# A change to a kernel

A Trainium2 kernel in raw Bass. Each change is traced through the code before it is run; then its result is given, and at the end why.

## The inputs

From the reference program:

~~~python
kernel_name = 'mk_conv_seq_d2_conv_nchw128_r2_b4e403'
~~~

The reference program's inputs, by name, type and shape:

~~~text
x: float32 [16, 64, 64, 64]
L0_conv_w1: float32 [64, 64, 3, 3]
L0_conv_b1: float32 [64]
L0_conv_w2: float32 [64, 64, 3, 3]
L0_conv_b2: float32 [64]
L1_conv_qkv_w: float32 [192, 64]
L1_conv_o1_w: float32 [64, 64]
L1_conv_o2_w: float32 [64, 64]
L1_conv_kln_w: float32 [8, 1, 8]
L1_conv_kln_b: float32 [8, 1, 8]
L1_conv_vln_w: float32 [8, 1, 8]
L1_conv_vln_b: float32 [8, 1, 8]
~~~

## The kernel

This version passes the check below. Parts that the changes do not touch are left out, as marked.

~~~python
import concourse.bass as bass
from concourse import mybir
from contextlib import ExitStack
F32 = mybir.dt.float32
F32R = mybir.dt.float32r
ALU = mybir.AluOpType
ACT = mybir.ActivationFunctionType
AX = mybir.AxisListType
IMAGES, CH, ROWS, COLS = 16, 64, 64, 64
P = 2 * CH
PAIRS = IMAGES // 2
GROUPS = ROWS // 2
SKEWED = GROUPS + 1
PIX = GROUPS * COLS
STEPS = 3
H_STEP = 1.0 / 3.0
K = 3
PADDED = COLS + 2
BANK = 512
HEADS, HD = 8, 8
KV = 2 * CH
LN_EPS = 1e-5
ONE = CH + 1
BLOCKS = PIX // P
PER_BANK = BANK // (2 * KV)
PROJ = BLOCKS // PER_BANK
PX_BANK = 2 * PER_BANK
TAILS = PIX // BANK
SIZES = ((7, 7, 7, 6, 6), (8, 8, 8, 8))
SLOTS = [(k, k % 2, (k // 2) % 2, k // 4) for k in range(4 * STEPS)]
CHUNKS = [(slot, img, conv, step, sum(SIZES[conv][:n]), size)
          for slot, img, conv, step in SLOTS for n, size in enumerate(SIZES[conv])]
NC = len(CHUNKS)
SLOT_END = [sum(c[0] <= slot for c in CHUNKS) for slot in range(len(SLOTS))]
CONV_BANKS = 3
RING = 4
assert NC % CONV_BANKS == 0
X_SPLIT = {46: (0, 0), 47: (0, 1), 48: (1, 0), 49: (1, 1)}
PROJECT, DEVIATION, INVERT, NORMALISE, OUTER, FOLD, UP, DOWN = (
    "project", "deviation", "invert", "normalise", "outer", "fold", "up", "down")
def steps(kind, img, *numbers):
    return [(kind, img, k) for k in numbers]
EARLY = {50: steps(PROJECT, 0, 0, 1, 2),
# ... lines 44 to 46 left out
LATE = {n: [] for n in range(NC)}
# ... lines 48 to 61 left out
for _img, _at in ((0, 17), (1, 22)):
    for _c in range(TAILS):
        LATE[_at + _c] += steps(UP, _img, _c)
    for _c in range(TAILS):
        LATE[_at + 1 + _c] += steps(DOWN, _img, _c)
EARLY_LAST = {50: steps(PROJECT, 0, 0, 1, 2, 3),
              51: steps(PROJECT, 0, 4, 5, 6, 7) + steps(DEVIATION, 0, 0, 1),
              52: steps(INVERT, 0, 0, 1) + steps(NORMALISE, 0, 0, 1),
              53: steps(NORMALISE, 0, 2, 3, 4, 5, 6, 7) + steps(OUTER, 0, 0, 1, 2, 3, 4, 5)}
LAST = (steps(OUTER, 0, 6, 7)
        + steps(PROJECT, 1, 0) + steps(FOLD, 0, 0) + steps(PROJECT, 1, 1) + steps(FOLD, 0, 1)
        + steps(PROJECT, 1, 2) + steps(FOLD, 0, 2) + steps(PROJECT, 1, 3) + steps(FOLD, 0, 3)
        + steps(DEVIATION, 1, 0) + steps(PROJECT, 1, 4) + steps(INVERT, 1, 0) + steps(PROJECT, 1, 5)
        + steps(NORMALISE, 1, 0, 1) + steps(PROJECT, 1, 6) + steps(NORMALISE, 1, 2) + steps(PROJECT, 1, 7)
        + steps(DEVIATION, 1, 1) + steps(NORMALISE, 1, 3) + steps(INVERT, 1, 1) + steps(NORMALISE, 1, 4, 5, 6, 7)
        + steps(UP, 0, 0) + steps(OUTER, 1, *range(PROJ))
        + steps(FOLD, 1, 0) + steps(UP, 0, 1) + steps(FOLD, 1, 1) + steps(DOWN, 0, 0) + steps(FOLD, 1, 2)
        + steps(UP, 0, 2) + steps(FOLD, 1, 3) + steps(DOWN, 0, 1) + steps(UP, 0, 3) + steps(DOWN, 0, 2)
        + steps(UP, 1, 0) + steps(DOWN, 0, 3) + steps(UP, 1, 1) + steps(DOWN, 1, 0) + steps(UP, 1, 2)
        + steps(DOWN, 1, 1) + steps(UP, 1, 3) + steps(DOWN, 1, 2, 3))
def ring_uses(early, late):
    return [s for part in (early, late) for s in sum(part.values(), []) if s[0] in (PROJECT, UP, DOWN)]
RING_USES = ring_uses(EARLY, LATE)
RING_LAST = ring_uses(EARLY_LAST, {0: LAST})
assert sorted(RING_USES) == sorted(RING_LAST)
assert len(RING_USES) % RING == 0
def i_is(i, value):
    return isinstance(i, int) and i == value
def conv_attention_kernel(nc, x, w1, b1, w2, b2, qkv_w, o1_w, o2_w, kln_w, kln_b, vln_w, vln_b, out):
# ... lines 91 to 93 left out
    with ctx:
        def sb(name, shape, dt=F32):
            return ctx.enter_context(nc.sbuf_tensor(name, shape, dt))
        def sem(name):
            return ctx.enter_context(nc.semaphore(name))
        def pair_of(name, shape, dt=F32):
            return [sb(f"{name}{k}", shape, dt) for k in range(2)]
        x_in = pair_of("x_in", [P, GROUPS, COLS])
        x_res = pair_of("x_res", [P, GROUPS, COLS])
        x_hi = pair_of("x_hi", [P, GROUPS + 2, PADDED], F32R)
        x_lo = pair_of("x_lo", [P, GROUPS + 2, PADDED], F32R)
        t_hi = pair_of("t_hi", [P, SKEWED, PADDED], F32R)
        t_lo = pair_of("t_lo", [P, SKEWED, PADDED], F32R)
        drain = [sb(f"drain{k}", [P, BANK]) for k in range(CONV_BANKS)]
        f = pair_of("f", [P, PIX])
        f_hi = pair_of("f_hi", [P, PIX], F32R)
        f_lo = pair_of("f_lo", [P, PIX], F32R)
        kv = sb("kv", [P, BLOCKS * 2 * 2, ONE])
        squares = pair_of("squares", [P, BANK])
        variance = sb("variance", [P, PROJ, BANK // HD])
        rstd = sb("rstd", [P, PROJ, BANK // HD])
        g = pair_of("g", [P, BANK])
        g_hi = pair_of("g_hi", [P, BANK], F32R)
        g_lo = pair_of("g_lo", [P, BANK], F32R)
        y = [sb(f"y{k}", [P, BANK]) for k in range(4)]
        w_hi = sb("w_hi", [P, 2 * 2 * K, P], F32R)
# ... lines 120 to 126 left out
        b1_col = sb("b1_col", [P, 1])
# ... lines 128 to 151 left out
        banks = [ctx.enter_context(nc.psum_tensor(f"bank{k}", [P, BANK], F32)) for k in range(8)]
        conv_ps = banks[0:CONV_BANKS]
        ring_ps = banks[CONV_BANKS:CONV_BANKS + RING]
        small_ps = banks[7]
        outer_ps = small_ps[0:ONE, 0:ONE]
# ... lines 157 to 172 left out
        drained = sem("drained")
        edge_cleared = sem("edge_cleared")
        residual_added = sem("residual_added")
        final_relu = sem("final_relu")
        hi_written = sem("hi_written")
# ... lines 178 to 180 left out
        x_split = sem("x_split")
        proj_ready = sem("proj_ready")
        proj_taken = sem("proj_taken")
        squares_summed = sem("squares_summed")
        std_ready = sem("std_ready")
        std_eps = sem("std_eps")
        rstd_ready = sem("rstd_ready")
        normalised = sem("normalised")
        small_ready = sem("small_ready")
        gw_hi_written = sem("gw_hi_written")
        small_taken = sem("small_taken")
        up_ready = sem("up_ready")
        gelu_done = sem("gelu_done")
        g_hi_written = sem("g_hi_written")
        g_split = sem("g_split")
        down_ready = sem("down_ready")
        down_added = sem("down_added")
        y_ready = sem("y_ready")
        stored = [sem(f"stored{k}") for k in range(4)]
        def w_ps(xx):
            return ring_ps[xx][:, 0:2 * P].rearrange("p (s o) -> p s o", s=2)
        block = ctx.enter_context(nc.Block())
        REST_DMAS = 3 + 3 + 4
        TAPS_AT, TRANSPOSE_AT, SPLIT_AT = {0: 1, 5: 2}, {1: 1, 6: 2}, {2: 1, 8: 2}
        @block.sync
        def _(sp):
            def load_half(i, k, half):
                groups = slice(16 * half, 16 * half + 16)
                for p in range(2):
                    sp.dma_start(x_in[k][CH * p:CH * p + CH, groups, :], x_v[i, k, p][:, groups, :]
                                 ).then_inc(x_loaded[k][half], 16)
            for half in range(2):
                load_half(0, 0, half)
            for p in range(2):
                sp.dma_start(b1_col[CH * p:CH * p + CH, :], b1.rearrange("(c a) -> c a", a=1)).then_inc(biases_in, 16)
                sp.dma_start(b2_col[CH * p:CH * p + CH, :], b2.rearrange("(c a) -> c a", a=1)).then_inc(biases_in, 16)
            for half in range(2):
# ... lines 218 to 220 left out
            for t, rows in enumerate((q_w[0:CH, :], kv_rows[0:CH, :], kv_rows[CH:P, :])):
                sp.dma_start(rows, qkv_v[t]).then_inc(rest_in, 16)
            sp.dma_start(o1_rows, o1_w).then_inc(rest_in, 16)
            for r in range(2):
                sp.dma_start(o_rows[:, r, :], o2_w).then_inc(rest_in, 16)
            for k, (w, b, mat) in enumerate(((kln_w, kln_b, k_affine), (vln_w, vln_b, v_affine))):
                sp.dma_start(ln_cols[:, k:k + 1], w.rearrange("h a d -> (h d) a")).then_inc(rest_in, 16)
                sp.dma_start(mat[CH:ONE, :], b.rearrange("h a d -> a (h d)")).then_inc(rest_in, 16)
            for k in range(4):
                sp.sem_inc(stored[k], 32)
            def load(i, k):
                sp.wait_ge(conv_out, i * NC + SLOT_END[2 + k])
                for half in range(2):
                    load_half(i + 1, k, half)
            def store(a, k, c):
                sp.wait_ge(y_ready, a * 2 * TAILS + k * TAILS + c + 1)
                for p in range(2):
                    sp.dma_start(out_v[a, k, p][:, c * 8:c * 8 + 8, :],
                                 y[c][CH * p:CH * p + CH, :].rearrange("c (j w) -> c j w", w=COLS)
                                 ).then_inc(stored[c], 16)
            def iteration(i, loads, stores):
                if loads:
                    load(i, 0)
                    load(i, 1)
                if stores:
                    for k in range(2):
                        for c in range(TAILS):
                            store(i - 1, k, c)
# ... lines 249 to 256 left out
        def _(pool):
# ... lines 258 to 261 left out
            for k in range(2):
                for t in (t_hi, t_lo):
                    nc.gpsimd.memset(t[k][:, :, 0:PADDED:PADDED - 1].bitcast(F32), 0.0).then_inc(consts_made, 1)
            nc.gpsimd.memset(kv[:, :, CH:ONE], 1.0).then_inc(consts_made, 1)
            nc.gpsimd.memset(head_mask[:, :, :], 1.0 / (ROWS * COLS)).then_inc(zeroed, 1)
            pool.wait_ge(zeroed, 2)
            nc.gpsimd.affine_select(out=head_mask[:, :, :], in_=head_mask[:, :, :], compare_op=ALU.is_ge, fill=0.0,
                                    base=0, pattern=[[-HD, HEADS], [0, HD]], channel_multiplier=1).then_inc(zeroed, 1)
            pool.wait_ge(zeroed, 3)
            nc.gpsimd.affine_select(out=head_mask[:, :, :], in_=head_mask[:, :, :], compare_op=ALU.is_ge, fill=0.0,
# ... lines 272 to 274 left out
        def _(act):
            act.dma_start(w_raw[0], w1.rearrange("o c y x -> o (c y x)")).then_inc(w_in[0], 16)
            def split_x_hi(i, k, half):
                groups = slice(16 * half, 16 * half + 16)
                inner = slice(16 * half + 1, 16 * half + 17)
                act.wait_ge(x_loaded[k][half], 32 * (i + 1))
                nc.scalar.activation(x_hi[k][:, inner, 1:COLS + 1], x_in[k][:, groups, :], ACT.Copy
                                     ).then_inc(x_hi_split, 1)
            def split_w_hi(k):
                act.wait_ge(transposed, k + 1)
                for xx in range(K):
                    at = k * 2 * K + xx
                    nc.scalar.activation(w_hi[:, at:at + K + 1:K, :], w_ps(xx), ACT.Copy).then_inc(w_hi_written, 1)
            split_w_hi(0)
            for half in range(2):
                split_x_hi(0, 0, half)
            act.wait_ge(biases_in, 16 * 4)
            def set_up(n):
                if n == 0:
                    for half in range(2):
                        split_x_hi(0, 1, half)
                if SPLIT_AT.get(n) == 1:
                    split_w_hi(1)
            def drain_conv(i, n):
                slot, img, conv, step, g0, size = CHUNKS[n]
                act.wait_ge(conv_ready, i * NC + n + 1)
                if not (i_is(i, 0) and n < CONV_BANKS):
                    act.wait_ge(conv_out, i * NC + n - CONV_BANKS + 1)
                to, at = drain[n % CONV_BANKS][:, 0:size * COLS], conv_ps[n % CONV_BANKS][:, 0:size * COLS]
                if conv == 0:
                    nc.scalar.activation(to, at, ACT.Relu, bias=b1_col[:, :]).then_inc(drained, 1)
                else:
                    nc.scalar.activation(to, at, ACT.Identity, bias=b2_third[:, :], scale=H_STEP).then_inc(drained, 1)
            def attention(a, todo, uses):
                for s in todo:
                    kind, img, k = s
                    if kind == PROJECT:
                        done = a * 2 * PROJ + img * PROJ + k
                        act.wait_ge(proj_ready, done + 1)
                        if img and k == 0:
                            act.wait_ge(small_ready, a * 10 + 1)
                        ps = ring_ps[uses.index(s) % RING]
                        nc.scalar.activation(kv[:, 2 * PX_BANK * k:2 * PX_BANK * (k + 1), 0:CH],
                                             ps[:, :].rearrange("p (g c) -> p g c", c=CH), ACT.Copy)
                        if img or k >= 2:
                            act.wait_ge(squares_summed, done - 1)
                        nc.scalar.activation(squares[k % 2][:, :], ps[:, :], ACT.Square).then_inc(proj_taken, 1)
                    elif kind == DEVIATION:
                        act.wait_ge(squares_summed, a * 2 * PROJ + img * PROJ + (k + 1) * PROJ // 2)
                        half = slice(k * PROJ // 2, (k + 1) * PROJ // 2)
                        nc.scalar.activation(rstd[:, half, :], variance[:, half, :], ACT.Sqrt,
                                             scale=1.0 / (HD - 1)).then_inc(std_ready, 1)
                    elif kind == UP:
                        done = a * 2 * TAILS + img * TAILS + k
                        act.wait_ge(up_ready, done + 1)
                        if img or k >= 2:
                            act.wait_ge(g_split, done - 1)
                        nc.scalar.activation(g[k % 2][:, :], ring_ps[uses.index(s) % RING][:, :], ACT.Gelu).then_inc(gelu_done, 1)
                    elif kind == DOWN:
                        act.wait_ge(down_added, a * 2 * TAILS + img * TAILS + k + 1)
                        nc.scalar.activation(y[k][:, :], y[k][:, :], ACT.Gelu).then_inc(y_ready, 1)
            def iteration(i, attends, splits, first=False):
                for n in range(NC):
                    drain_conv(i, n)
                    if first:
                        set_up(n)
                    if attends:
                        attention(i - 1, LATE[n], RING_USES)
                    attention(i, EARLY.get(n, []) if splits else EARLY_LAST.get(n, []),
                              RING_USES if splits else RING_LAST)
                    if splits and n in X_SPLIT:
                        split_x_hi(i + 1, *X_SPLIT[n])
# ... lines 347 to 352 left out
        def _(dve):
            v = nc.vector
            steps = 0
            def link(instruction):
                nonlocal steps
                steps += 1
                instruction.then_inc(setup_step, 1)
                dve.wait_ge(setup_step, steps)
            def taps(k):
                v.memset(w_taps[k][:, :, 0, :], 0.0)
                v.memset(w_taps[k][:, :, K + 1, :], 0.0)
                dve.wait_ge(w_in[k], 16)
                raw = w_raw[k].rearrange("o (c y x) -> o y x c", y=K, x=K)
                for r in range(K):
                    last = v.tensor_copy(w_taps[k][:, :, 1 + r, :], raw[:, r if k == 0 else K - 1 - r, :, :])
                return last
            def split_w_lo(k):
                for xx in range(K):
                    at = k * 2 * K + xx
                    dve.wait_ge(w_hi_written, k * K + xx + 1)
                    last = v.tensor_tensor(w_lo[:, at:at + K + 1:K, :], w_ps(xx),
                                           w_hi[:, at:at + K + 1:K, :].bitcast(F32), ALU.subtract)
                return last
            def split_x_lo(i, k, half):
                groups = slice(16 * half, 16 * half + 16)
                inner = slice(16 * half + 1, 16 * half + 17)
                dve.wait_ge(x_hi_split, i * 4 + 2 * k + half + 1)
                v.tensor_tensor(x_lo[k][:, inner, 1:COLS + 1], x_in[k][:, groups, :],
                                x_hi[k][:, inner, 1:COLS + 1].bitcast(F32), ALU.subtract).then_inc(x_split, 1)
            def split_small(hi, lo, value):
                link(v.tensor_copy(hi, value))
                return v.tensor_tensor(lo, value, hi.bitcast(F32), ALU.subtract)
            def set_up(n):
                if n == 0:
                    for half in range(2):
                        split_x_lo(0, 1, half)
                if TAPS_AT.get(n) == 1:
                    dve.wait_ge(biases_in, 16 * 4)
                    link(v.tensor_scalar(b2_third[:, :], b2_col[:, :], H_STEP, None, ALU.mult))
                    taps(1).then_inc(taps_ready, 1)
                if SPLIT_AT.get(n) == 1:
                    split_w_lo(1).then_inc(weights_split, 1)
                if TAPS_AT.get(n) == 2:
                    for w in (kvw_hi, kvw_lo, *gw_hi, *gw_lo, o2_hi, o2_lo):
                        v.memset(w[:, :].bitcast(F32), 0.0)
                    v.memset(kv_head[CH:ONE, :], 0.0)
                    v.memset(q_w[CH:ONE, :], 0.0)
                    dve.wait_ge(rest_in, 16 * REST_DMAS)
                    v.tensor_copy(kv_rows2[:, 1, :], kv_rows2[:, 0, :])
                    v.tensor_copy(ident2[:, 0, :], ident[0:CH, 0:CH])
                    v.tensor_copy(ident2[:, 1, :], ident[0:CH, 0:CH])
                    v.tensor_scalar(k_affine[0:CH, :], ident[0:CH, 0:CH], ln_cols[:, 0:1], None, ALU.mult)
                    v.tensor_scalar(v_affine[0:CH, :], ident[0:CH, 0:CH], ln_cols[:, 1:2], None, ALU.mult
                                    ).then_inc(taps_ready, 1)
                if SPLIT_AT.get(n) == 2:
                    dve.wait_ge(transposed, 3)
                    heads = banks[7][:, 0:KV].rearrange("p (h d) -> p h d", d=HD)
                    link(v.tensor_reduce(kvw_sum, heads, AX.X, ALU.add))
                    link(v.tensor_scalar(kvw_mean, kvw_sum, 1.0 / HD, None, ALU.mult))
                    link(v.tensor_tensor(kvw_centred.rearrange("p (h d) -> p h d", d=HD), heads,
                                         kvw_mean.rearrange("p (h a) -> p h a", a=1).broadcast_to([P, KV // HD, HD]),
                                         ALU.subtract))
                    for p in range(2):
                        rows = slice(CH * p, CH * p + CH)
                        split_small(kvw_hi[rows, KV * p:KV * p + KV], kvw_lo[rows, KV * p:KV * p + KV],
                                    kvw_centred[rows, :])
                        split_small(o2_hi[rows, CH * p:CH * p + CH], o2_lo[rows, CH * p:CH * p + CH],
                                    banks[7][rows, KV:KV + CH])
                    v.tensor_copy(o1_t[:, :], banks[7][0:CH, KV + CH:KV + 2 * CH]).then_inc(weights_split, 1)
            dve.wait_ge(ident_made, 1)
            taps(0).then_inc(taps_ready, 1)
            for k in range(2):
                for t in (x_hi, x_lo):
                    v.memset(t[k][:, :, 0:PADDED:PADDED - 1].bitcast(F32), 0.0)
                    v.memset(t[k][:, 0:GROUPS + 2:GROUPS + 1, 1:COLS + 1].bitcast(F32), 0.0)
            split_w_lo(0).then_inc(weights_split, 1)
            for half in range(2):
                split_x_lo(0, 0, half)
            dve.wait_ge(consts_made, 6)
            def take_conv(i, n):
                slot, img, conv, step, g0, size = CHUNKS[n]
                dve.wait_ge(drained, i * NC + n + 1)
                value = drain[n % CONV_BANKS][:, 0:size * COLS].rearrange("p (j w) -> p j w", w=COLS)
                if conv == 0:
                    hi, lo = (t[img][:, g0:g0 + size, 1:COLS + 1] for t in (t_hi, t_lo))
                    before = 2 * sum(c[2] == 0 for c in SLOTS[:slot])
                    c1_slots = 2 * sum(c[2] == 0 for c in SLOTS)
                    if g0 == 0:
                        v.memset(value[CH:P, 0, :], 0.0).then_inc(edge_cleared, 1)
                        dve.wait_ge(edge_cleared, i * c1_slots + before + 1)
                    if g0 + size == SKEWED:
                        v.memset(value[0:CH, size - 1, :], 0.0).then_inc(edge_cleared, 1)
                        dve.wait_ge(edge_cleared, i * c1_slots + before + 2)
                else:
                    before = sum(c[2] for c in CHUNKS[:n])
                    groups = slice(g0, g0 + size)
                    pixels = slice(g0 * COLS, (g0 + size) * COLS)
                    source = (x_in if step == 0 else x_res)[img][:, groups, :]
                    total = x_res[img][:, groups, :] if step < STEPS - 1 else value
                    v.tensor_tensor(total, value, source, ALU.add).then_inc(residual_added, 1)
                    dve.wait_ge(residual_added, i * sum(c[2] for c in CHUNKS) + before + 1)
                    value = total
                    if step == STEPS - 1:
                        value = f[img][:, pixels]
                        v.tensor_scalar(value, drain[n % CONV_BANKS][:, :], 0.0, None, ALU.max).then_inc(final_relu, 1)
                        dve.wait_ge(final_relu, i * 2 * TAILS + img * TAILS + g0 // size + 1)
                        hi, lo = f_hi[img][:, pixels], f_lo[img][:, pixels]
                    else:
                        hi, lo = (t[img][:, g0 + 1:g0 + 1 + size, 1:COLS + 1] for t in (x_hi, x_lo))
                v.tensor_copy(hi, value).then_inc(hi_written, 1)
                dve.wait_ge(hi_written, i * NC + n + 1)
                v.tensor_tensor(lo, value, hi.bitcast(F32), ALU.subtract).then_inc(conv_out, 1)
            def attention(a, todo, uses):
                for s in todo:
                    kind, img, k = s
                    bank = a * 2 * PROJ + img * PROJ + k
                    tail = a * 2 * TAILS + img * TAILS + k
                    if kind == PROJECT:
                        dve.wait_ge(proj_taken, bank + 1)
                        v.tensor_reduce(variance[:, k, :], squares[k % 2][:, :].rearrange("p (h d) -> p h d", d=HD),
                                        AX.X, ALU.add).then_inc(squares_summed, 1)
                    elif kind == INVERT:
                        half = rstd[:, k * PROJ // 2:(k + 1) * PROJ // 2, :]
                        dve.wait_ge(std_ready, a * 4 + img * 2 + k + 1)
                        v.tensor_scalar(half, half, LN_EPS, None, ALU.add).then_inc(std_eps, 1)
                        dve.wait_ge(std_eps, a * 4 + img * 2 + k + 1)
                        v.reciprocal(half, half).then_inc(rstd_ready, 1)
                    elif kind == NORMALISE:
                        dve.wait_ge(rstd_ready, a * 4 + img * 2 + k // (PROJ // 2) + 1)
                        rows = kv[:, 2 * PX_BANK * k:2 * PX_BANK * (k + 1), 0:CH].rearrange("p g (h d) -> p g h d", d=HD)
                        scale = rstd[:, k, :].rearrange("p (g h a) -> p g h a", h=HEADS, a=1)
                        v.tensor_tensor(rows, rows, scale.broadcast_to([P, 2 * PX_BANK, HEADS, HD]), ALU.mult
                                        ).then_inc(normalised, 1)
                    elif kind == OUTER and k == PROJ - 1:
                        dve.wait_ge(small_ready, a * 10 + img * 5 + 1)
                        v.tensor_copy(outer_sb[:, :], outer_ps).then_inc(small_taken, 1)
                    elif kind == FOLD:
                        dve.wait_ge(small_ready, a * 10 + img * 5 + k + 2)
                        if k == 0:
                            v.tensor_copy(half_affine[:, :], half_ps).then_inc(small_taken, 1)
                        elif k == 1:
                            v.tensor_tensor(kv_head[0:CH, :], head_ps, head_mask[:, :, :].rearrange("p h d -> p (h d)"),
                                            ALU.mult).then_inc(small_taken, 1)
                        elif k == 2:
                            v.tensor_tensor(mix[:, 0, :], mix_ps, ident2[:, 0, :], ALU.add)
                            v.tensor_tensor(mix[:, 1, :], mix_ps, ident2[:, 1, :], ALU.add).then_inc(small_taken, 1)
                        else:
                            for p in range(2):
                                rows, cols = slice(CH * p, CH * p + CH), slice(CH * p, CH * p + CH)
                                v.tensor_copy(gw_hi[img][rows, cols], gw_ps[rows, :]).then_inc(gw_hi_written, 1)
                                dve.wait_ge(gw_hi_written, a * 4 + img * 2 + p + 1)
                                low = v.tensor_tensor(gw_lo[img][rows, cols], gw_ps[rows, :],
                                                      gw_hi[img][rows, cols].bitcast(F32), ALU.subtract)
                            low.then_inc(small_taken, 1)
                    elif kind == UP:
                        dve.wait_ge(gelu_done, tail + 1)
                        if img or k >= 2:
                            dve.wait_ge(down_ready, tail - 1)
                        v.tensor_copy(g_hi[k % 2][:, :], g[k % 2][:, :]).then_inc(g_hi_written, 1)
                        dve.wait_ge(g_hi_written, tail + 1)
                        v.tensor_tensor(g_lo[k % 2][:, :], g[k % 2][:, :], g_hi[k % 2][:, :].bitcast(F32),
                                        ALU.subtract).then_inc(g_split, 1)
                    elif kind == DOWN:
                        dve.wait_ge(down_ready, tail + 1)
                        dve.wait_ge(stored[k], 32 * (a * 2 + img + 1))
                        v.tensor_tensor(y[k][:, :], ring_ps[uses.index(s) % RING][:, :], f[img][:, BANK * k:BANK * (k + 1)],
                                        ALU.add).then_inc(down_added, 1)
            def iteration(i, attends, splits, first=False):
                for n in range(NC):
                    take_conv(i, n)
                    if first:
                        set_up(n)
                    if attends:
                        attention(i - 1, LATE[n], RING_USES)
                    attention(i, EARLY.get(n, []) if splits else EARLY_LAST.get(n, []),
                              RING_USES if splits else RING_LAST)
                    if splits and n in X_SPLIT:
                        split_x_lo(i + 1, *X_SPLIT[n])
# ... lines 531 to 536 left out
        def _(pe):
            mm = nc.tensor.matmul
            def transpose_taps(k):
                pe.wait_ge(taps_ready, k + 1)
                for xx in range(K):
                    for q in range(4):
                        last = nc.tensor.transpose(w_ps(xx)[:, q // 2, CH * (q % 2):CH * (q % 2 + 1)],
                                                   w_taps[k][:, xx, q:q + 2, :].rearrange("o s c -> o (s c)"),
                                                   ident[0:CH, 0:CH])
                last.then_inc(transposed, 1)
            def transpose_rest():
                pe.wait_ge(taps_ready, 3)
                nc.tensor.transpose(banks[7][:, 0:KV], kv_rows2.rearrange("o r c -> o (r c)"), ident[:, :])
                nc.tensor.transpose(banks[7][:, KV:KV + CH], o_rows.rearrange("o r c -> o (r c)"), ident[0:CH, 0:CH])
                nc.tensor.transpose(banks[7][0:CH, KV + CH:KV + 2 * CH], o1_rows, ident[0:CH, 0:CH]
                                    ).then_inc(transposed, 1)
            def set_up(n):
                if TRANSPOSE_AT.get(n) == 1:
                    transpose_taps(1)
                if TRANSPOSE_AT.get(n) == 2:
                    transpose_rest()
            transpose_taps(0)
            pe.wait_ge(weights_split, 1)
            def three(ps, lhs, rhs, first, last):
                mm(ps, lhs[0], rhs[0], start=first, stop=False)
                mm(ps, lhs[0], rhs[1], start=False, stop=False)
                return mm(ps, lhs[1], rhs[0], start=False, stop=last)
            def convolve(i, n):
                slot, img, conv, step, g0, size = CHUNKS[n]
                if slot < 2:
                    pe.wait_ge(x_split, i * 4 + 2 * slot + 1 + (g0 + size >= GROUPS // 2))
                elif g0 == 0:
                    if i_is(i, 0) and slot == 2:
                        pe.wait_ge(weights_split, 2)
                    pe.wait_ge(conv_out, i * NC + SLOT_END[slot - 2])
                if not (i_is(i, 0) and n < CONV_BANKS):
                    pe.wait_ge(drained, i * NC + n - CONV_BANKS + 1)
                hi, lo = (x_hi, x_lo) if conv == 0 else (t_hi, t_lo)
                ps = conv_ps[n % CONV_BANKS][:, 0:size * COLS]
                for stack in range(2):
                    for xx in range(K):
                        at = (conv * 2 + (stack if conv == 0 else 1 - stack)) * K + xx
                        groups, cols = slice(g0 + stack, g0 + stack + size), slice(xx, xx + COLS)
                        last = three(ps, (w_hi[:, at, :], w_lo[:, at, :]),
                                     (hi[img][:, groups, cols], lo[img][:, groups, cols]),
                                     stack == 0 and xx == 0, stack == 1 and xx == K - 1)
                last.then_inc(conv_ready, 1)
            def ring_free(a, s, uses):
                r = uses.index(s)
                if r >= RING:
                    kind, img, k = uses[r - RING]
                    if kind == PROJECT:
                        pe.wait_ge(proj_taken, a * 2 * PROJ + img * PROJ + k + 1)
                    elif kind == UP:
                        pe.wait_ge(gelu_done, a * 2 * TAILS + img * TAILS + k + 1)
                    else:
                        pe.wait_ge(down_added, a * 2 * TAILS + img * TAILS + k + 1)
                return ring_ps[r % RING]
            def attention(a, todo, uses):
                for s in todo:
                    kind, img, k = s
                    tail = a * 2 * TAILS + img * TAILS + k
                    if kind == PROJECT:
                        pe.wait_ge(conv_out, a * NC + SLOT_END[9 + img] + k // 2 + 1)
                        if i_is(a, 0) and k == 0:
                            pe.wait_ge(weights_split, 3)
                        ps = ring_free(a, s, uses)
                        for j in range(PER_BANK):
                            at = slice(P * (PER_BANK * k + j), P * (PER_BANK * k + j + 1))
                            to = ps[:, 2 * KV * j:2 * KV * (j + 1)]
                            mm(to, f_hi[img][:, at], kvw_hi[:, :], start=True, stop=False)
                            mm(to, f_hi[img][:, at], kvw_lo[:, :], start=False, stop=False)
                            last = mm(to, f_lo[img][:, at], kvw_hi[:, :], start=False, stop=True)
                        last.then_inc(proj_ready, 1)
                    elif kind == OUTER:
                        pe.wait_ge(normalised, a * 2 * PROJ + img * PROJ + k + 1)
                        if img and k == 0:
                            pe.wait_ge(small_taken, a * 10 + 5)
                        for j in range(PX_BANK):
                            at = 2 * (PX_BANK * k + j)
                            last = mm(outer_ps, kv[:, at, :], kv[:, at + 1, :], start=(k == 0 and j == 0),
                                      stop=(k == PROJ - 1 and j == PX_BANK - 1))
                        if k == PROJ - 1:
                            last.then_inc(small_ready, 1)
                    elif kind == FOLD:
                        pe.wait_ge(small_taken, a * 10 + img * 5 + k + 1)
                        if k == 0:
                            last = mm(half_ps, outer_sb[:, :], k_affine[:, :], start=True, stop=True)
                        elif k == 1:
                            last = mm(head_ps, half_affine[:, :], v_affine[:, :], start=True, stop=True)
                        elif k == 2:
                            last = mm(mix_ps, kv_head[:, :], q_w[:, :], start=True, stop=True)
                        else:
                            last = mm(gw_ps, mix[:, :, :].rearrange("p r c -> p (r c)"), o1_t[:, :],
                                      start=True, stop=True)
                        last.then_inc(small_ready, 1)
                    elif kind == UP:
                        if k == 0:
                            pe.wait_ge(small_taken, a * 10 + img * 5 + 5)
                        at = slice(BANK * k, BANK * (k + 1))
                        three(ring_free(a, s, uses)[:, :], (gw_hi[img][:, :], gw_lo[img][:, :]), (f_hi[img][:, at], f_lo[img][:, at]),
                              True, True).then_inc(up_ready, 1)
                    elif kind == DOWN:
                        pe.wait_ge(g_split, tail + 1)
                        three(ring_free(a, s, uses)[:, :], (o2_hi[:, :], o2_lo[:, :]), (g_hi[k % 2][:, :], g_lo[k % 2][:, :]),
                              True, True).then_inc(down_ready, 1)
            def iteration(i, attends, splits, first=False):
                for n in range(NC):
                    convolve(i, n)
                    if first:
                        set_up(n)
                    if attends:
                        attention(i - 1, LATE[n], RING_USES)
                    attention(i, EARLY.get(n, []) if splits else EARLY_LAST.get(n, []),
                              RING_USES if splits else RING_LAST)
# ... lines 652 to 656 left out
_INS = ["x", "L0_conv_w1", "L0_conv_b1", "L0_conv_w2", "L0_conv_b2", "L1_conv_qkv_w", "L1_conv_o1_w", "L1_conv_o2_w",
        "L1_conv_kln_w", "L1_conv_kln_b", "L1_conv_vln_w", "L1_conv_vln_b"]
def kernel(**inputs):
# ... lines 660 to 664 left out
    for name in _INS:
        a = np.ascontiguousarray(inputs[name])
        arrays[f"in_{name}"] = a
        args.append(nc.dram_tensor(f"in_{name}", a.shape, mybir.dt.from_np(a.dtype), kind="ExternalInput").ap())
    args.append(nc.dram_tensor("out", (IMAGES, CH, ROWS, COLS), F32, kind="ExternalOutput").ap())
# ... lines 670 to 673 left out
~~~

## The check

Each version is built for the chip and then run in the instruction-level simulator with its race detector on. The run must end, and the outputs must be finite and agree with the reference within bounds. A version can fail by a data race, a semaphore race, a deadlock, NaN or inf, wrong values, a read of memory that it has not written, or a refusal by the build. The simulator fills memory that was never written with NaN and refuses most reads of bytes that still belong to an earlier tile.

## Change 1, to the kernel above

~~~diff
--- before.py
+++ after.py
@@ -66,19 +66,18 @@
         LATE[_at + 1 + _c] += steps(DOWN, _img, _c)
 EARLY_LAST = {50: steps(PROJECT, 0, 0, 1, 2, 3),
               51: steps(PROJECT, 0, 4, 5, 6, 7) + steps(DEVIATION, 0, 0, 1),
-              52: steps(INVERT, 0, 0, 1) + steps(NORMALISE, 0, 0, 1),
-              53: steps(NORMALISE, 0, 2, 3, 4, 5, 6, 7) + steps(OUTER, 0, 0, 1, 2, 3, 4, 5)}
-LAST = (steps(OUTER, 0, 6, 7)
-        + steps(PROJECT, 1, 0) + steps(FOLD, 0, 0) + steps(PROJECT, 1, 1) + steps(FOLD, 0, 1)
-        + steps(PROJECT, 1, 2) + steps(FOLD, 0, 2) + steps(PROJECT, 1, 3) + steps(FOLD, 0, 3)
-        + steps(DEVIATION, 1, 0) + steps(PROJECT, 1, 4) + steps(INVERT, 1, 0) + steps(PROJECT, 1, 5)
-        + steps(NORMALISE, 1, 0, 1) + steps(PROJECT, 1, 6) + steps(NORMALISE, 1, 2) + steps(PROJECT, 1, 7)
-        + steps(DEVIATION, 1, 1) + steps(NORMALISE, 1, 3) + steps(INVERT, 1, 1) + steps(NORMALISE, 1, 4, 5, 6, 7)
-        + steps(UP, 0, 0) + steps(OUTER, 1, *range(PROJ))
-        + steps(FOLD, 1, 0) + steps(UP, 0, 1) + steps(FOLD, 1, 1) + steps(DOWN, 0, 0) + steps(FOLD, 1, 2)
-        + steps(UP, 0, 2) + steps(FOLD, 1, 3) + steps(DOWN, 0, 1) + steps(UP, 0, 3) + steps(DOWN, 0, 2)
-        + steps(UP, 1, 0) + steps(DOWN, 0, 3) + steps(UP, 1, 1) + steps(DOWN, 1, 0) + steps(UP, 1, 2)
-        + steps(DOWN, 1, 1) + steps(UP, 1, 3) + steps(DOWN, 1, 2, 3))
+              52: steps(INVERT, 0, 0) + steps(PROJECT, 1, 0, 1),
+              53: steps(INVERT, 0, 1) + steps(NORMALISE, 0, 0, 1) + steps(PROJECT, 1, 2, 3)}
+LAST = (steps(PROJECT, 1, 4, 5) + steps(NORMALISE, 0, 2, 3) + steps(OUTER, 0, 0, 1, 2, 3) + steps(DEVIATION, 1, 0)
+        + steps(PROJECT, 1, 6, 7) + steps(NORMALISE, 0, 4, 5, 6, 7) + steps(OUTER, 0, 4, 5, 6, 7)
+        + steps(DEVIATION, 1, 1) + steps(INVERT, 1, 0) + steps(FOLD, 0, 0) + steps(NORMALISE, 1, 0)
+        + steps(FOLD, 0, 1) + steps(NORMALISE, 1, 1) + steps(FOLD, 0, 2) + steps(INVERT, 1, 1) + steps(FOLD, 0, 3)
+        + steps(NORMALISE, 1, 2) + steps(UP, 0, 0) + steps(NORMALISE, 1, 3, 4) + steps(UP, 0, 1)
+        + steps(NORMALISE, 1, 5) + steps(DOWN, 0, 0) + steps(NORMALISE, 1, 6) + steps(UP, 0, 2)
+        + steps(NORMALISE, 1, 7) + steps(DOWN, 0, 1) + steps(OUTER, 1, *range(PROJ)) + steps(FOLD, 1, 0)
+        + steps(UP, 0, 3) + steps(FOLD, 1, 1) + steps(DOWN, 0, 2) + steps(FOLD, 1, 2) + steps(DOWN, 0, 3)
+        + steps(FOLD, 1, 3) + steps(UP, 1, 0, 1) + steps(DOWN, 1, 0) + steps(UP, 1, 2) + steps(DOWN, 1, 1)
+        + steps(UP, 1, 3) + steps(DOWN, 1, 2, 3))
 def ring_uses(early, late):
     return [s for part in (early, late) for s in sum(part.values(), []) if s[0] in (PROJECT, UP, DOWN)]
 RING_USES = ring_uses(EARLY, LATE)
@@ -98,10 +97,11 @@
             return ctx.enter_context(nc.semaphore(name))
         def pair_of(name, shape, dt=F32):
             return [sb(f"{name}{k}", shape, dt) for k in range(2)]
-        x_in = pair_of("x_in", [P, GROUPS, COLS])
+        x_in_both = sb("x_in", [P, BLOCKS * 2 * 2 * ONE])
+        x_in = [x_in_both[:, PIX * k:PIX * (k + 1)].rearrange("p (j w) -> p j w", w=COLS) for k in range(2)]
         x_res = pair_of("x_res", [P, GROUPS, COLS])
-        x_hi = pair_of("x_hi", [P, GROUPS + 2, PADDED], F32R)
-        x_lo = pair_of("x_lo", [P, GROUPS + 2, PADDED], F32R)
+        x_hi = pair_of("x_hi", [P, GROUPS, PADDED], F32R)
+        x_lo = pair_of("x_lo", [P, GROUPS, PADDED], F32R)
         t_hi = pair_of("t_hi", [P, SKEWED, PADDED], F32R)
         t_lo = pair_of("t_lo", [P, SKEWED, PADDED], F32R)
         drain = [sb(f"drain{k}", [P, BANK]) for k in range(CONV_BANKS)]
@@ -109,6 +109,7 @@
         f_hi = pair_of("f_hi", [P, PIX], F32R)
         f_lo = pair_of("f_lo", [P, PIX], F32R)
         kv = sb("kv", [P, BLOCKS * 2 * 2, ONE])
+        kv_last = x_in_both[:, :].rearrange("p (g c) -> p g c", c=ONE)
         squares = pair_of("squares", [P, BANK])
         variance = sb("variance", [P, PROJ, BANK // HD])
         rstd = sb("rstd", [P, PROJ, BANK // HD])
@@ -191,7 +192,6 @@
         small_taken = sem("small_taken")
         up_ready = sem("up_ready")
         gelu_done = sem("gelu_done")
-        g_hi_written = sem("g_hi_written")
         g_split = sem("g_split")
         down_ready = sem("down_ready")
         down_added = sem("down_added")
@@ -276,9 +276,8 @@
             act.dma_start(w_raw[0], w1.rearrange("o c y x -> o (c y x)")).then_inc(w_in[0], 16)
             def split_x_hi(i, k, half):
                 groups = slice(16 * half, 16 * half + 16)
-                inner = slice(16 * half + 1, 16 * half + 17)
                 act.wait_ge(x_loaded[k][half], 32 * (i + 1))
-                nc.scalar.activation(x_hi[k][:, inner, 1:COLS + 1], x_in[k][:, groups, :], ACT.Copy
+                nc.scalar.activation(x_hi[k][:, groups, 1:COLS + 1], x_in[k][:, groups, :], ACT.Copy
                                      ).then_inc(x_hi_split, 1)
             def split_w_hi(k):
                 act.wait_ge(transposed, k + 1)
@@ -302,19 +301,23 @@
                     act.wait_ge(conv_out, i * NC + n - CONV_BANKS + 1)
                 to, at = drain[n % CONV_BANKS][:, 0:size * COLS], conv_ps[n % CONV_BANKS][:, 0:size * COLS]
                 if conv == 0:
-                    nc.scalar.activation(to, at, ACT.Relu, bias=b1_col[:, :]).then_inc(drained, 1)
+                    nc.scalar.activation(to, at, ACT.Relu, bias=b1_col[:, :])
+                    nc.scalar.activation(t_hi[img][:, g0:g0 + size, 1:COLS + 1],
+                                         at.rearrange("p (j w) -> p j w", w=COLS), ACT.Relu, bias=b1_col[:, :]
+                                         ).then_inc(drained, 1)
                 else:
                     nc.scalar.activation(to, at, ACT.Identity, bias=b2_third[:, :], scale=H_STEP).then_inc(drained, 1)
             def attention(a, todo, uses):
                 for s in todo:
                     kind, img, k = s
+                    rows = kv_last if img and uses is RING_LAST else kv
                     if kind == PROJECT:
                         done = a * 2 * PROJ + img * PROJ + k
                         act.wait_ge(proj_ready, done + 1)
-                        if img and k == 0:
+                        if img and k == 0 and uses is RING_USES:
                             act.wait_ge(small_ready, a * 10 + 1)
                         ps = ring_ps[uses.index(s) % RING]
-                        nc.scalar.activation(kv[:, 2 * PX_BANK * k:2 * PX_BANK * (k + 1), 0:CH],
+                        nc.scalar.activation(rows[:, 2 * PX_BANK * k:2 * PX_BANK * (k + 1), 0:CH],
                                              ps[:, :].rearrange("p (g c) -> p g c", c=CH), ACT.Copy)
                         if img or k >= 2:
                             act.wait_ge(squares_summed, done - 1)
@@ -329,7 +332,10 @@
                         act.wait_ge(up_ready, done + 1)
                         if img or k >= 2:
                             act.wait_ge(g_split, done - 1)
-                        nc.scalar.activation(g[k % 2][:, :], ring_ps[uses.index(s) % RING][:, :], ACT.Gelu).then_inc(gelu_done, 1)
+                            act.wait_ge(down_ready, done - 1)
+                        ps = ring_ps[uses.index(s) % RING]
+                        nc.scalar.activation(g[k % 2][:, :], ps[:, :], ACT.Gelu)
+                        nc.scalar.activation(g_hi[k % 2][:, :], ps[:, :], ACT.Gelu).then_inc(gelu_done, 1)
                     elif kind == DOWN:
                         act.wait_ge(down_added, a * 2 * TAILS + img * TAILS + k + 1)
                         nc.scalar.activation(y[k][:, :], y[k][:, :], ACT.Gelu).then_inc(y_ready, 1)
@@ -375,10 +381,9 @@
                 return last
             def split_x_lo(i, k, half):
                 groups = slice(16 * half, 16 * half + 16)
-                inner = slice(16 * half + 1, 16 * half + 17)
                 dve.wait_ge(x_hi_split, i * 4 + 2 * k + half + 1)
-                v.tensor_tensor(x_lo[k][:, inner, 1:COLS + 1], x_in[k][:, groups, :],
-                                x_hi[k][:, inner, 1:COLS + 1].bitcast(F32), ALU.subtract).then_inc(x_split, 1)
+                v.tensor_tensor(x_lo[k][:, groups, 1:COLS + 1], x_in[k][:, groups, :],
+                                x_hi[k][:, groups, 1:COLS + 1].bitcast(F32), ALU.subtract).then_inc(x_split, 1)
             def split_small(hi, lo, value):
                 link(v.tensor_copy(hi, value))
                 return v.tensor_tensor(lo, value, hi.bitcast(F32), ALU.subtract)
@@ -424,7 +429,6 @@
             for k in range(2):
                 for t in (x_hi, x_lo):
                     v.memset(t[k][:, :, 0:PADDED:PADDED - 1].bitcast(F32), 0.0)
-                    v.memset(t[k][:, 0:GROUPS + 2:GROUPS + 1, 1:COLS + 1].bitcast(F32), 0.0)
             split_w_lo(0).then_inc(weights_split, 1)
             for half in range(2):
                 split_x_lo(0, 0, half)
@@ -436,13 +440,15 @@
                 if conv == 0:
                     hi, lo = (t[img][:, g0:g0 + size, 1:COLS + 1] for t in (t_hi, t_lo))
                     before = 2 * sum(c[2] == 0 for c in SLOTS[:slot])
-                    c1_slots = 2 * sum(c[2] == 0 for c in SLOTS)
+                    edges = 2 * sum(c[2] == 0 for c in SLOTS)
                     if g0 == 0:
-                        v.memset(value[CH:P, 0, :], 0.0).then_inc(edge_cleared, 1)
-                        dve.wait_ge(edge_cleared, i * c1_slots + before + 1)
+                        v.memset(value[CH:P, 0, :], 0.0)
+                        v.memset(hi[CH:P, 0, :].bitcast(F32), 0.0).then_inc(edge_cleared, 1)
+                        dve.wait_ge(edge_cleared, i * edges + before + 1)
                     if g0 + size == SKEWED:
-                        v.memset(value[0:CH, size - 1, :], 0.0).then_inc(edge_cleared, 1)
-                        dve.wait_ge(edge_cleared, i * c1_slots + before + 2)
+                        v.memset(value[0:CH, size - 1, :], 0.0)
+                        v.memset(hi[0:CH, size - 1, :].bitcast(F32), 0.0).then_inc(edge_cleared, 1)
+                        dve.wait_ge(edge_cleared, i * edges + before + 2)
                 else:
                     before = sum(c[2] for c in CHUNKS[:n])
                     groups = slice(g0, g0 + size)
@@ -458,13 +464,14 @@
                         dve.wait_ge(final_relu, i * 2 * TAILS + img * TAILS + g0 // size + 1)
                         hi, lo = f_hi[img][:, pixels], f_lo[img][:, pixels]
                     else:
-                        hi, lo = (t[img][:, g0 + 1:g0 + 1 + size, 1:COLS + 1] for t in (x_hi, x_lo))
-                v.tensor_copy(hi, value).then_inc(hi_written, 1)
-                dve.wait_ge(hi_written, i * NC + n + 1)
+                        hi, lo = (t[img][:, groups, 1:COLS + 1] for t in (x_hi, x_lo))
+                    v.tensor_copy(hi, value).then_inc(hi_written, 1)
+                    dve.wait_ge(hi_written, i * sum(c[2] for c in CHUNKS) + before + 1)
                 v.tensor_tensor(lo, value, hi.bitcast(F32), ALU.subtract).then_inc(conv_out, 1)
             def attention(a, todo, uses):
                 for s in todo:
                     kind, img, k = s
+                    rows = kv_last if img and uses is RING_LAST else kv
                     bank = a * 2 * PROJ + img * PROJ + k
                     tail = a * 2 * TAILS + img * TAILS + k
                     if kind == PROJECT:
@@ -479,7 +486,7 @@
                         v.reciprocal(half, half).then_inc(rstd_ready, 1)
                     elif kind == NORMALISE:
                         dve.wait_ge(rstd_ready, a * 4 + img * 2 + k // (PROJ // 2) + 1)
-                        rows = kv[:, 2 * PX_BANK * k:2 * PX_BANK * (k + 1), 0:CH].rearrange("p g (h d) -> p g h d", d=HD)
+                        rows = rows[:, 2 * PX_BANK * k:2 * PX_BANK * (k + 1), 0:CH].rearrange("p g (h d) -> p g h d", d=HD)
                         scale = rstd[:, k, :].rearrange("p (g h a) -> p g h a", h=HEADS, a=1)
                         v.tensor_tensor(rows, rows, scale.broadcast_to([P, 2 * PX_BANK, HEADS, HD]), ALU.mult
                                         ).then_inc(normalised, 1)
@@ -498,7 +505,7 @@
                             v.tensor_tensor(mix[:, 1, :], mix_ps, ident2[:, 1, :], ALU.add).then_inc(small_taken, 1)
                         else:
                             for p in range(2):
-                                rows, cols = slice(CH * p, CH * p + CH), slice(CH * p, CH * p + CH)
+                                rows = cols = slice(CH * p, CH * p + CH)
                                 v.tensor_copy(gw_hi[img][rows, cols], gw_ps[rows, :]).then_inc(gw_hi_written, 1)
                                 dve.wait_ge(gw_hi_written, a * 4 + img * 2 + p + 1)
                                 low = v.tensor_tensor(gw_lo[img][rows, cols], gw_ps[rows, :],
@@ -506,10 +513,6 @@
                             low.then_inc(small_taken, 1)
                     elif kind == UP:
                         dve.wait_ge(gelu_done, tail + 1)
-                        if img or k >= 2:
-                            dve.wait_ge(down_ready, tail - 1)
-                        v.tensor_copy(g_hi[k % 2][:, :], g[k % 2][:, :]).then_inc(g_hi_written, 1)
-                        dve.wait_ge(g_hi_written, tail + 1)
                         v.tensor_tensor(g_lo[k % 2][:, :], g[k % 2][:, :], g_hi[k % 2][:, :].bitcast(F32),
                                         ALU.subtract).then_inc(g_split, 1)
                     elif kind == DOWN:
@@ -520,6 +523,8 @@
             def iteration(i, attends, splits, first=False):
                 for n in range(NC):
                     take_conv(i, n)
+                    if not splits and n == SLOT_END[3]:
+                        v.memset(kv_last[:, :, CH:ONE], 1.0)
                     if first:
                         set_up(n)
                     if attends:
@@ -571,15 +576,18 @@
                     pe.wait_ge(conv_out, i * NC + SLOT_END[slot - 2])
                 if not (i_is(i, 0) and n < CONV_BANKS):
                     pe.wait_ge(drained, i * NC + n - CONV_BANKS + 1)
-                hi, lo = (x_hi, x_lo) if conv == 0 else (t_hi, t_lo)
-                ps = conv_ps[n % CONV_BANKS][:, 0:size * COLS]
-                for stack in range(2):
+                hi, lo, pad = (x_hi, x_lo, 1) if conv == 0 else (t_hi, t_lo, 0)
+                top, bottom = conv == 0 and g0 == 0, conv == 0 and g0 + size == SKEWED
+                for nth, stack in enumerate((1, 0) if top else (0, 1)):
+                    skip_first, skip_last = int(top and stack == 0), int(bottom and stack == 1)
+                    ps = conv_ps[n % CONV_BANKS][:, skip_first * COLS:(size - skip_last) * COLS]
+                    groups = slice(g0 + stack - pad + skip_first, g0 + stack - pad + size - skip_last)
                     for xx in range(K):
                         at = (conv * 2 + (stack if conv == 0 else 1 - stack)) * K + xx
-                        groups, cols = slice(g0 + stack, g0 + stack + size), slice(xx, xx + COLS)
+                        cols = slice(xx, xx + COLS)
                         last = three(ps, (w_hi[:, at, :], w_lo[:, at, :]),
                                      (hi[img][:, groups, cols], lo[img][:, groups, cols]),
-                                     stack == 0 and xx == 0, stack == 1 and xx == K - 1)
+                                     nth == 0 and xx == 0, nth == 1 and xx == K - 1)
                 last.then_inc(conv_ready, 1)
             def ring_free(a, s, uses):
                 r = uses.index(s)
@@ -595,6 +603,7 @@
             def attention(a, todo, uses):
                 for s in todo:
                     kind, img, k = s
+                    rows = kv_last if img and uses is RING_LAST else kv
                     tail = a * 2 * TAILS + img * TAILS + k
                     if kind == PROJECT:
                         pe.wait_ge(conv_out, a * NC + SLOT_END[9 + img] + k // 2 + 1)
@@ -614,7 +623,7 @@
                             pe.wait_ge(small_taken, a * 10 + 5)
                         for j in range(PX_BANK):
                             at = 2 * (PX_BANK * k + j)
-                            last = mm(outer_ps, kv[:, at, :], kv[:, at + 1, :], start=(k == 0 and j == 0),
+                            last = mm(outer_ps, rows[:, at, :], rows[:, at + 1, :], start=(k == 0 and j == 0),
                                       stop=(k == PROJ - 1 and j == PX_BANK - 1))
                         if k == PROJ - 1:
                             last.then_inc(small_ready, 1)
~~~

### Trace

1. Hunks in order.
- `EARLY_LAST` and `LAST` are rescheduled: PROJECT of image 1 now starts in chunk 52, before image 0 is normalised.
- `x_in` becomes two views of `x_in_both` [P, 4160]; `x_hi`/`x_lo` lose two pad rows; `kv_last` aliases `x_in_both`.
- `g_hi_written` is removed.
- ACT: `split_x_hi` indices; `drain_conv` also writes `t_hi`; PROJECT picks kv or kv_last; UP writes `g_hi` with a `down_ready` wait.
- DVE: `split_x_lo` indices, a border memset gone, edge memsets on `hi`, `tensor_copy` and `hi_written` only for conv 1, NORMALISE rows, UP shortened, ones memset into `kv_last` at n == `SLOT_END[3]`.
- PE: `convolve` skips border groups; OUTER reads `rows`.

2. Constants. PIX = 2048, BLOCKS = 16, PER_BANK = 2, PROJ = 8, PX_BANK = 4, TAILS = 4, NC = 3·(10+8) = 54. Ring uses are 16 PROJECT + 8 UP + 8 DOWN = 32 in both lists, so both asserts hold.

3. Does `kv_last` fit, and is it free? It needs 64·65 = 4160 floats, and `x_in_both` has exactly that. `SLOT_END[3]` = 5+5+4+4 = 18. The last read of `x_in` is the step-0 residual in slots 2 and 3, chunks 10 to 17. DVE takes chunk 18 and then memsets column 64. ACT writes columns 0:64 from chunk 52 on, after PE's PROJECT has waited on `conv_out`, which DVE raises after the memset. No load follows in the last iteration by the `loads` flag, though the calls themselves are left out. The x_in growth of 256 bytes is outweighed by the four x buffers, each 528 bytes smaller.

4. Does the shortened convolution cover every PSUM element? Chunk 0, conv 0, g0 = 0, size = 7: the order is stack 1, then 0. Stack 1 reads x groups 0..6 into the whole output, with start on its first matmul. Stack 0 has skip_first = 1: groups 0..5 into columns 64:448, which adds. Middle g0 = 14, size 7: stack 0 reads 13..19, stack 1 reads 14..20. The x_split wait is 2, because 21 >= 16. Last g0 = 27, size 6: stack 0 reads 26..31, and stack 1 reads 27..31 into columns 0:320. The omitted terms were zero rows. The first matmul clears and writes the full output, so later narrower ones accumulate as the Trainium skill's PSUM page describes.

5. May ACT write `t_hi` while PE still reads it? For slot 4 chunks ACT waits on `conv_ready`. PE completes matmuls in program order, so slot 2's conv 1 reads of t[0] are finished. DVE's last read of that `t_hi` is ordered by `conv_out` i·NC + n − 2. The DVE edge memset follows `drained`. The `edge_cleared` wait after the second memset covers the first too, DVE being strict FIFO. `hi_written` now counts only conv 1 chunks: 24 per iteration, and `before` counts the same set. Counts agree.

6. UP without the DVE copy. ACT waits `down_ready >= done − 1` before overwriting `g[k%2]` and `g_hi[k%2]`. In LAST, UP(0,2) needs down_ready 1, and DOWN(0,0) is ahead of it. UP(1,0) needs 3, and UP(1,1) needs 4, with DOWN(0,3) ahead of both. UP(1,2) needs 5, with DOWN(1,0) ahead. `g_lo` is written after `gelu_done`, so PE's earlier reads are finished through ACT's wait. No cycle here.

7. Now the schedule and its single buffers. `variance` and `rstd` are [P, 8, 64], indexed by k alone and shared by both images. `variance`: DEVIATION(0,0,1) on ACT precedes ACT's PROJECT(1,0), whose `proj_taken` DVE awaits before rewriting variance[0]. Ordered.

8. `rstd`: what orders ACT's DEVIATION(1,0), which writes rstd[:, 0:4, :], after DVE's last read for image 0? Values below are relative to this iteration's base. ACT's sole wait there is
`act.wait_ge(squares_summed, a * 2 * PROJ + img * PROJ + (k + 1) * PROJ // 2)` = 12.
DVE's order is: chunk 52 INVERT(0,0), PROJECT(1,0), (1,1); chunk 53 INVERT(0,1), NORMALISE(0,0), (0,1), PROJECT(1,2), (1,3); then LAST: PROJECT(1,4), (1,5), NORMALISE(0,2), (0,3). The value 12 arrives at PROJECT(1,3). So NORMALISE(0,0) and (0,1) and both INVERTs are covered, but NORMALISE(0,2) and (0,3) come after the increment.

9. Could another ACT wait cover them? ACT's instructions before DEVIATION(1,0) are PROJECT(1,4) and (1,5). These wait `proj_ready` 13 and 14 and `squares_summed` up to done − 1 = 12. PE issues PROJECT(1,4), (1,5) before OUTER(0,0), the first place where it waits on `normalised`; ring_free for them waits on `proj_taken` of PROJECT(1,0) and (1,1). Nothing therefore carries DVE's NORMALISE(0,2) to ACT.
NORMALISE reads `scale = rstd[:, k, :]` for k = 2, 3 while ACT may write `rstd[:, half, :]` with Sqrt output. DVE gets there only after `proj_taken` 14 and two reductions; ACT is free to start the Sqrt right after its Square for (1,5). A real overlap.

10. Is the old order different? There all NORMALISE(0,·) stood in chunk 53 before DVE's PROJECT(1,0), so `squares_summed` 12 implied them. The reordering removed that implication.

11. Second half: DEVIATION(1,1) writes rstd[:, 4:8, :] after `squares_summed` 16, raised by PROJECT(1,7) on DVE. NORMALISE(0,4..7) follow it on DVE. PE's PROJECT(1,6) sits after OUTER(0,3), which carries `normalised` 4 only. NORMALISE(0,4..7) remain unordered too.

12. Deadlock check of LAST: OUTER(0,0..3) on PE waits `normalised` 4, which DVE reaches after PROJECT(1,5), already issued by PE. FOLD(0,0) waits `small_taken` 1 from OUTER(0,7), ahead on both engines. DVE's INVERT(1,0) waits `std_ready` 3, which ACT raises early. No cycle is seen.

13. Weighing: conv, aliasing and gelu changes close. The missing order on `rstd` is on every schedule, since no semaphore links the read to the overwrite; wrong values could follow from it, but the race comes first. The forecast is a data race between ACT's Sqrt of DEVIATION(1,0) and DVE's NORMALISE(0,2)/(0,3) in the final iteration.

Verdict before the run: it fails with a data race (chance of passing: 4 in 100).

### Result

The version failed with a data race.

~~~text
RaceCondition: Single-core race (core 0)
READ(rstd) without proper synchronization with prior op WRITE(rstd) which is Activation instruction #1162, but this READ is only synchronized with Activation instructions through #1161.
Prior Instruction I-1432 : ACT Activation wait:S[squares_summed]>=124 out=[dt.float32@rstd_set:[[512, 128], [1, 256]]] in=[dt.float32@variance_set:[[512, 128], [1, 256]], 0, 0.14285714285714285, 0] func=ActivationFunctionType.Sqrt  update:S[std_ready]++1
Current Instruction I-3033 : DVE TensorTensor wait:S[rstd_ready]>=29 out=[dt.float32@kv_set+1040:[[4160, 128], [65, 8], [1, 64]]] in=[dt.float32@kv_set+1040:[[4160, 128], [65, 8], [1, 64]], dt.float32@rstd_set+128:[[512, 128], [1, 64], [0, 8]]] op=AluOpType.mult  update:S[normalised]++1
~~~

## Trying a fix

Steps 8 to 11 found this fault: `squares_summed` >= 124 marks DEVIATION(1,0) at a = 7, and `rstd_ready` >= 29 with rstd+128 marks NORMALISE(0,2). A repair needs ACT to wait on `normalised` before either Sqrt of image 1; that keeps the new schedule and covers step 11's second half.

~~~diff
--- before.py
+++ after.py
@@ -325,4 +325,6 @@
                     elif kind == DEVIATION:
                         act.wait_ge(squares_summed, a * 2 * PROJ + img * PROJ + (k + 1) * PROJ // 2)
+                        if img:
+                            act.wait_ge(normalised, a * 2 * PROJ + (k + 1) * PROJ // 2)
                         half = slice(k * PROJ // 2, (k + 1) * PROJ // 2)
                         nc.scalar.activation(rstd[:, half, :], variance[:, half, :], ACT.Sqrt,
~~~

At a = 7 the Sqrts now wait for `normalised` 116 and 120, so DVE's reads of each half of `rstd` are over. Both counts come from items ahead of the DEVIATION in `LAST`, so no cycle forms; earlier iterations already order them through `small_ready`, if the left-out schedule keeps its order. No space is added. The remaining risk is a second fault later in `LAST`, around `kv_last` or the new gelu writes, but their waits close when recounted. Chance of passing: 88 in 100.

The patched version passed the check.

The run confirms that the added wait closes the race in the simulator; the patched version was not run on a chip. It cures the fault: with a single `rstd`, each Sqrt of image 1 waits for the last of the four NORMALISE of image 0 that read its half. It takes away only the unsafe overlap of each Sqrt with those four, and no part of the change. A separate `rstd` for image 1, if it fits, would remove the overwrite too, so the wait is one repair and not the only one. The pass does not test the two halves apart.

## Why change 1 failed

The deciding rule is that an overwrite must wait for the last read of the old contents. The architecture page of the Trainium skill says that engines synchronise only through semaphores and calls unsynced access to the same memory a real hazard.

In the last iteration of the passing kernel at least two orders protected `rstd`. Every NORMALISE of image 0 preceded DVE's PROJECT(1,0), so ACT's wait on `squares_summed` implied them. ACT's PROJECT(1,0) also waited on `small_ready`, which OUTER(0,7) raises after all eight NORMALISE of image 0. The new schedule broke the first order, and the added condition `uses is RING_USES` dropped the second wait from the last iteration.

On a chip, image 0 could be scaled by image 1's uninverted deviations (not run).

The trace in hindsight. The forecast was right, and steps 8 and 9 decided it. Step 10 is false where it says "all NORMALISE(0,·) stood in chunk 53": NORMALISE(0,0) and (0,1) stood in chunk 52, and 2 to 7 in 53. Its conclusion holds, but neither it nor step 1 names the `small_ready` wait that the change dropped from the last iteration. Step 11's second overlap, DEVIATION(1,1) against NORMALISE(0,4) to (0,7), was not reported, but it follows from the same code; in the patched version the same wait orders it. Step 3 rested partly on the left-out iteration calls. The first result did not settle the closed doubts on convolution, aliasing and gelu; the patched version's pass supports the trace on these points in the simulator.

To carry over. When a schedule is reordered so that a second image starts before the first is finished, list each buffer indexed without the image and check that some chain of waits and program order puts the overwrite after the last read of the old contents in the new order. Check as well what each dropped wait used to order.
